# A change to a kernel

A Trainium2 kernel in raw Bass. Each change is traced through the code before it is run; then its result is given, and at the end why.

## The inputs

The reference program's inputs, by name, type and shape:

~~~text
x: float32 [32, 256, 384]
adj: float32 [32, 256, 256]
L0_gnn_Wq: float32 [384, 384]
L0_gnn_Wk: float32 [384, 384]
L0_gnn_Wv: float32 [384, 384]
L0_gnn_bv: float32 [384]
L0_gnn_Wo: float32 [384, 384]
L0_gnn_bo: float32 [384]
L1_gnn_W_left: float32 [2, 384, 384]
L1_gnn_W_right: float32 [2, 384, 384]
L1_gnn_W_lin: float32 [2, 384, 384]
L1_gnn_b_lin: float32 [2, 384]
L1_gnn_ln_a: float32 [2, 384]
L1_gnn_ln_b: float32 [2, 384]
~~~

## The kernel

This version passes the check below. Parts that the changes do not touch are left out, as marked.

~~~python
from contextlib import ExitStack
import concourse.bass as bass
from concourse import mybir
P = 128
F32 = mybir.dt.float32
F32R = mybir.dt.float32r
ALU = mybir.AluOpType
ACT = mybir.ActivationFunctionType
LN_EPS = 1e-5
STD_EPS = 1e-3
SUM_EPS = 1e-10
def at(turn, per_turn, k):
    return turn * per_turn + k
def adj_resnorm_kernel(nc, x, adj, Wq, Wk, Wv, bv, Wo, bo, Wl, Wr, Wlin, b_lin, ln_a, ln_b, out):
    B, N, H = x.shape
    LAYERS = Wl.shape[0]
    HEADS = 12
    HD = H // HEADS
    NT = N // P
    HC = H // P
    PER = P // HD
    PAIRS = HEADS // 2
    SCALE = float(H) ** -0.5
    assert (NT, HC, PER, LAYERS) == (2, 3, 4, 2)
    MATS = [Wq, Wk, Wv, Wo] + [w[l] for l in range(LAYERS) for w in (Wl, Wr, Wlin)]
    Q_, K_, V_, O_ = range(4)
    LEFT, RIGHT, LIN = (lambda l: 4 + 3 * l), (lambda l: 5 + 3 * l), (lambda l: 6 + 3 * l)
    BIAS = [bv, bo] + [b_lin[l] for l in range(LAYERS)]
    BV, BO, BL = 0, 1, 2
    VAL = [0, 128, 224, 352]
    SLOT = [VAL[j] - HD * j for j in range(PER)]
    VW = VAL[-1] + HD
    NSTAGE = 5
    with ExitStack() as ctx:
        def sb(name, shape, dt=F32):
            return ctx.enter_context(nc.sbuf_tensor(name, shape, dt))
        def sem(name):
            return ctx.enter_context(nc.semaphore(name))
# ... lines 39 to 54 left out
        SR = 3 * HD
        v_hi = sb("v_hi", [P, NT, HC, VW], F32R)
        v_lo = sb("v_lo", [P, NT, HC, VW], F32R)
        prob = sb("prob", [P, 2, 2, NT, N])
# ... lines 59 to 62 left out
        rsum = sb("rsum", [P, HEADS, NT])
# ... lines 64 to 80 left out
        cz = sb("cz", [P, NT, H])
        stat_b = sb("stat_b", [P, NT, 8])
        den = sb("den", [P, NT])
        rden = sb("rden", [P, NT])
        std_b = sb("std_b", [P, NT])
        rstd_b = sb("rstd_b", [P, NT])
        def bias_at(first, second, n):
            return (first, second)[n // 2][0:1].rearrange("p a b -> p (a b)")[:, n % 2 * H:(n % 2 + 1) * H]
# ... lines 89 to 92 left out
        bank = [ctx.enter_context(nc.psum_tensor(f"bank{i}", [P, 512], F32)) for i in range(8)]
# ... lines 94 to 115 left out
        qk_lo = sem("qk_lo_done")
# ... lines 117 to 119 left out
        v_lo_s = sem("v_lo_done")
# ... lines 121 to 126 left out
        s_rn = sem("row_factor_ready")
        s_norm = sem("probs_normalised")
# ... lines 129 to 145 left out
        res_kept = sem("x1_residual_kept")
# ... lines 147 to 166 left out
        c_copy = sem("ctx_scaled")
        b_stat = sem("ctx_stats")
        b_aggr = sem("ctx_stats_joined")
        b_var = sem("ctx_var_ready")
        b_std = sem("ctx_std")
        b_stde = sem("ctx_std_plus_eps")
        b_rstd = sem("ctx_rstd")
        z_ready = sem("ctx_normalised")
        f_mul = sem("final_scaled")
        f_add = sem("final_shifted")
        f_res = sem("final_residual_added")
        f_stat = sem("final_stats")
        f_aggr = sem("final_stats_joined")
        f_var = sem("final_var_ready")
        f_rstd = sem("final_rstd")
        f_out = sem("final_ready")
        stored = sem("out_stored")
        LAYER = ["T0", "T1", "M0", "M1", "M2", "L0", "L1", "U0", "U1", "C0", "C1"]
        UNITS = [(l, u) for l in range(LAYERS) for u in LAYER]
        LAST = {"T0": (h_lo_s, 4, 1), "T1": (h_lo_s, 4, 2), "M0": (m_lo_s, 6, 1), "M1": (m_lo_s, 6, 2),
                "M2": (m_lo_s, 6, 3), "L0": (l_lo_s, 4, 1), "L1": (l_lo_s, 4, 2), "U0": (u_mask, 4, 1),
                "U1": (u_mask, 4, 2), "C0": (c_copy, 4, 1), "C1": (c_copy, 4, 2)}
        def b_bank(l, u):
            return bank[5 + UNITS.index((l, u)) % 3]
        def b_bank_free(pe, l, u, tb, first):
            i = UNITS.index((l, u))
            before = [k for k in range(len(UNITS)) if k % 3 == i % 3]
            n = before.index(i)
            pl, pu = UNITS[before[n - 1]]
            s, per, k = LAST[pu]
            if n > 0:
                pe.wait_ge(s, at(tb, per, pl * per // LAYERS + k))
            elif not first:
                pe.wait_ge(s, at(tb - 1, per, pl * per // LAYERS + k))
        def r32(ap):
            return ap.bitcast(F32)
        def v_view(v, n, a):
            o = VAL[2 * a]
            return v[:, n, :, o:o + 160].rearrange("p c (j w) -> p c j w", w=32)[:, :, 0:5:4, :]
        def v_src(n, a):
            return bank[1 + n][:, 0:H].rearrange("p (c j w) -> p c j w", c=HC, w=HD)[:, :, 2 * a:2 * a + 2, :]
        ORDER = [
            "XT", ("QK", 0), ("t", 0), "keep", ("QK", 1), ("m", 0, 0), ("QK", 2), ("m", 0, 1), ("m", 0, 2),
            "V", ("l", 0), ("S", 0), ("u", 0), ("S", 1), ("N", 0), ("e", 0), ("T", 0),
            ("S", 2), ("N", 1), ("PV", 0), ("T", 1), ("c", 0), ("S", 3), ("N", 2), ("z", 0), ("PV", 1), ("T", 2),
            ("t", 1), ("S", 4), ("N", 3), ("m", 1, 0), ("PV", 2), ("m", 1, 1), ("T", 3), ("m", 1, 2), ("l", 1),
            ("S", 5), ("N", 4), ("PV", 3), ("T", 4), ("u", 1), ("N", 5), ("PV", 4), ("e", 1), ("T", 5),
            ("c", 1), ("PV", 5), "AT", ("z", 1), "O", "fin",
        ]
        def steps(do_a, do_b):
            for s in ORDER:
                name = s if isinstance(s, str) else s[0]
                if do_a if name.isupper() else do_b:
                    yield name, (() if isinstance(s, str) else s[1:])
        def turns(eng, body):
            body(0, None, True, False, True, False, True)
            body(1, 0, True, True, False, True, True)
            with eng.Fori(2, B - 1) as t:
                body(t, t - 1, True, True, False, False, True)
            body(B - 1, B - 2, True, True, False, False, False)
            body(None, B - 1, False, True, False, False, False)
        def wait_apart(eng, s, value):
            eng.wait_ge(s, value)
            eng.sem_inc(passed[eng.engine], 1)
        block = ctx.enter_context(nc.Block())
        @block.sync
        def _(sp):
            def load_x(t):
                sp.dma_start(xin[:, :, :], x[t, :, :].rearrange("(n p) h -> p n h", p=P)).then_inc(x_in, 16)
            def load_adj(t):
                sp.dma_start(adj_in[:, :, :], adj[t, :, :].rearrange("(n p) m -> p n m", p=P)).then_inc(adj_ld, 16)
            for i in range(len(MATS) * HC):
                if i >= NSTAGE:
                    sp.wait_ge(s_wt, i - NSTAGE + 1)
                sp.dma_start(wstage[:, i % NSTAGE * H:(i % NSTAGE + 1) * H],
                             MATS[i // HC][i % HC * P:(i % HC + 1) * P, :]).then_inc(s_w[i % NSTAGE], 16)
                if i == 2:
                    load_x(0)
                    load_adj(0)
                if i == NSTAGE - 1:
                    for n, b in enumerate(BIAS):
                        sp.dma_start(bias_raw[n], b.rearrange("(a h) -> a h", a=1)).then_inc(s_bias, 16)
                    sp.dma_start(a_col[:, :], ln_a[0, :].rearrange("(c p) -> p c", p=P),
                                 allow_slow_non_contiguous=True).then_inc(s_col, 16)
                    sp.dma_start(b_col[:, :], ln_b[0, :].rearrange("(c p) -> p c", p=P),
                                 allow_slow_non_contiguous=True).then_inc(s_col, 16)
                    sp.dma_start(a_row[:, :], ln_a[1, :].partition_broadcast(P)).then_inc(s_col, 16)
                    sp.dma_start(b_row[:, :], ln_b[1, :].partition_broadcast(P)).then_inc(s_col, 16)
            sp.wait_ge(s_blo, len(BIAS))
            for n in range(len(BIAS)):
                for part, row in ((bias_hi, SR), (bias_lo, SR + 1)):
                    sp.dma_start(r32(stack[row:row + 1, 0, 2 * n:2 * n + 2, :].rearrange("p a b -> p (a b)")[:, 0:H]),
                                 r32(part[n])).then_inc(s_brow, 16)
            def body(ta, tb, do_a, do_b, first_a, first_b, more):
                for name, arg in steps(do_a, do_b):
                    if name == "XT" and more:
                        sp.wait_ge(xt_full, at(ta, 2, 2))
                        load_x(ta + 1)
                    if name == "QK":
                        c, = arg
                        sp.wait_ge(qk_lo, at(ta, HC, c + 1))
                        part = qk_part[:, c % 2, :, :]
                        for j in range(PER):
                            src = part[HD * j:HD * (j + 1), :, :]
                            h = PER * c + j
                            for r, (a, step) in enumerate(((0, 2), (0, 3), (1, 1))):
                                sp.dma_start(r32(stack[HD * r:HD * (r + 1), :, h, :]),
                                             r32(src[:, a:a + step + 1:step, :])).then_inc(stacked[c], 16)
                    if name == "V":
                        if not first_a:
                            sp.wait_ge(res_kept, at(ta - 1, 1, 1))
                        sp.dma_start(x1[:, :, :], x[ta, :, :].rearrange("(n p) h -> p n h", p=P)).then_inc(x_res, 16)
                    if name == "AT" and more:
                        sp.wait_ge(masks, at(ta, 1, 1))
                        load_adj(ta + 1)
                    if name == "fin":
                        sp.wait_ge(f_out, at(tb, 2, 2))
                        sp.dma_start(out[tb, :, :].rearrange("(n p) h -> p n h", p=P), cz[:, :, :]).then_inc(stored, 16)
            turns(sp, body)
            sp.wait_ge(stored, 16 * B)
        @block.tensor
        def _(pe):
            def mm3(o, lh, ll, rh, rl, start, stop):
                pe.matmul(o, lh, rh, start=start, stop=False)
                pe.matmul(o, lh, rl, start=False, stop=False)
                return pe.matmul(o, ll, rh, start=False, stop=stop)
            def bias(o, n, start):
                return pe.matmul(o, stack[SR:SR + 2, 1, 0, 0:P],
                                 stack[SR:SR + 2, 0, 2 * n:2 * n + 2, :].rearrange("p a b -> p (a b)")[:, 0:H],
                                 start=start, stop=False)
# ... lines 297 to 308 left out
            def body(ta, tb, do_a, do_b, first_a, first_b, more):
                for name, arg in steps(do_a, do_b):
# ... lines 311 to 320 left out
                    if name == "QK":
# ... lines 322 to 328 left out
                        b = bank[(2, 3, 0)[m]]
# ... lines 330 to 335 left out
                    if name == "V":
                        for n in range(NT):
                            if n == 1:
                                pe.wait_ge(qk_lo, at(ta, HC, 1))
                            o = bank[1 + n][:, 0:H]
# ... lines 341 to 345 left out
                    if name == "S":
                        for h in (2 * arg[0], 2 * arg[0] + 1):
                            if h % PER == 0:
                                pe.wait_ge(stacked[h // PER], at(ta, 16 * 3 * PER, 16 * 3 * PER))
                            if h == 0:
                                pe.wait_ge(qk_lo, at(ta, HC, HC))
                            elif h == 1:
                                pe.wait_ge(v_lo_s, at(ta, 2 * NT, 2))
                            else:
# ... lines 355 to 360 left out
                    if name == "T":
                        g, = arg
                        pe.wait_ge(s_norm, at(ta, PAIRS, g + 1))
                        for i in range(2):
                            h = 2 * g + i
                            if h == 0:
                                pe.wait_ge(v_lo_s, at(ta, 2 * NT, 4))
                            elif h >= 2:
# ... lines 369 to 408 left out
                    if name == "t":
# ... lines 410 to 437 left out
                    if name == "l":
# ... lines 439 to 460 left out
                    if name == "c":
# ... lines 462 to 473 left out
        def _(act):
            for i in range(len(MATS) * HC):
                act.wait_ge(s_wt, i + 1)
                act.activation(w_hi[:, i // HC, :, i % HC * P:(i % HC + 1) * P],
                               bank[i % 4][:, 0:H].rearrange("p (c o) -> p c o", c=HC), ACT.Copy,
                               scale=0.5 * SCALE if i // HC == Q_ else 1.0).then_inc(s_whi, 1)
            def body(ta, tb, do_a, do_b, first_a, first_b, more):
                for name, arg in steps(do_a, do_b):
# ... lines 482 to 489 left out
                    if name == "QK":
# ... lines 491 to 496 left out
                        act.activation(qk_part[:, m % 2, 0:3:2, :],
                                       bank[(2, 3, 0)[m]][:, :].rearrange("p (a n) -> p a n", a=2),
# ... lines 499 to 541 left out
                    if name == "AT":
                        act.wait_ge(at_full, at(ta, 1, 1))
                        if not first_a:
                            act.wait_ge(u_adj, at(ta - 1, LAYERS, LAYERS))
                        act.activation(adjT[:, :, :], bank[2][:, :].rearrange("p (k n) -> p k n", k=NT),
                                       ACT.Copy).then_inc(at_done, 1)
                    if name == "t":
# ... lines 549 to 575 left out
                    if name == "l":
                        l, = arg
                        if l > 0 or not first_b:
                            act.wait_ge(c_full, at(tb, 4, 2) if l > 0 else at(tb - 1, 4, 4))
                        for n in range(NT):
                            act.wait_ge(l_full, at(tb, 4, 2 * l + n + 1))
# ... lines 582 to 591 left out
                    if name == "e":
                        l, = arg
                        act.wait_ge(u_adj, at(tb, LAYERS, l + 1))
                        act.wait_ge(u_full, at(tb, 4, 2 * l + 2))
                        act.activation(e_hi, ex[:, :, :], ACT.Copy).then_inc(e_hi_s, 1)
                    if name == "c":
                        l, = arg
                        if l == 0 and not first_b:
                            act.wait_ge(stored, at(tb - 1, 16, 16))
                        if l == 1:
                            act.wait_ge(t_full, at(tb, 4, 4))
# ... lines 603 to 608 left out
        def _(dve):
            dve.memset(r32(stack[SR:P, 1, 0, 0:P]), 1.0).then_inc(s_zero, 1)
# ... lines 611 to 616 left out
            for i in range(len(MATS) * HC):
                dst = slice(i % HC * P, (i % HC + 1) * P)
                dve.wait_ge(s_whi, i + 1)
                dve.scalar_tensor_tensor(out=w_lo[:, i // HC, :, dst],
                                         in0=bank[i % 4][:, 0:H].rearrange("p (c o) -> p c o", c=HC),
                                         scalar=0.5 * SCALE if i // HC == Q_ else 1.0,
                                         in1=r32(w_hi[:, i // HC, :, dst]),
                                         op0=ALU.mult, op1=ALU.subtract).then_inc(s_wlo, 1)
            def body(ta, tb, do_a, do_b, first_a, first_b, more):
                for name, arg in steps(do_a, do_b):
# ... lines 627 to 632 left out
                    if name == "QK":
                        m, = arg
                        dve.wait_ge(qk_hi, at(ta, HC, m + 1))
                        dve.tensor_tensor(qk_part[:, m % 2, 1:4:2, :],
                                          bank[(2, 3, 0)[m]][:, :].rearrange("p (a n) -> p a n", a=2),
                                          r32(qk_part[:, m % 2, 0:3:2, :]), ALU.subtract).then_inc(qk_lo, 1)
                    if name == "V":
                        for n in range(NT):
# ... lines 641 to 659 left out
                    if name == "N":
# ... lines 661 to 665 left out
                        dve.scalar_tensor_tensor(out=rsum[:, hs, :], in0=asum[:, hs, :], scalar=0.0,
                                                 in1=rsum[:, hs, :], op0=ALU.not_equal,
                                                 op1=ALU.mult).then_inc(s_rn, 1)
                    if name == "T":
                        g, = arg
# ... lines 671 to 680 left out
                    if name == "O":
# ... lines 682 to 692 left out
                        dve.tensor_scalar(rstd_a[:, :], stat_a[:, :, 7], LN_EPS, None,
                                          ALU.add).then_inc(a_var, 1)
                        dve.wait_ge(a_rstd, at(ta, 1, 1))
                        for n in range(NT):
                            dve.tensor_scalar(x1[:, n, :], x1[:, n, :], stat_a[:, n, 6:7], rstd_a[:, n:n + 1],
                                              ALU.subtract, ALU.mult).then_inc(x1_ready, 1)
                    if name == "t":
                        l, = arg
# ... lines 701 to 716 left out
                    if name == "m":
                        l, u = arg
                        dve.wait_ge(m_hi_s, at(tb, 6, 3 * l + u + 1))
                        dve.tensor_tensor(m_lo[:, 2 * u:2 * u + 2, :],
                                          b_bank(l, f"M{u}")[:, :].rearrange("p (c n) -> p c n", c=2),
                                          r32(m_hi[:, 2 * u:2 * u + 2, :]), ALU.subtract).then_inc(m_lo_s, 1)
                    if name == "l":
                        l, = arg
# ... lines 725 to 745 left out
                    if name == "e":
                        l, = arg
                        dve.wait_ge(e_hi_s, at(tb, 2, l + 1))
                        dve.tensor_tensor(e_lo, ex[:, :, :], r32(e_hi), ALU.subtract).then_inc(e_lo_s, 1)
                    if name == "c":
                        l, = arg
                        for n in range(NT):
# ... lines 753 to 757 left out
                            dve.wait_ge(c_den, at(tb, 4, 2 * l + n + 1))
                            dve.reciprocal(rden[:, n:n + 1], den[:, n:n + 1]).then_inc(c_rden, 1)
                    if name == "z":
                        l, = arg
                        for n in range(NT):
                            dve.wait_ge(c_copy, at(tb, 4, 2 * l + n + 1))
                            dve.bn_stats(stat_b[:, n, 0:6], cz[:, n, :]).then_inc(b_stat, 1)
                        wait_apart(dve, b_stat, at(tb, 4, 2 * l + 2))
                        for n in range(NT):
                            dve.bn_aggr(stat_b[:, n, 6:8], stat_b[:, n, 0:6]).then_inc(b_aggr, 1)
                        dve.wait_ge(b_aggr, at(tb, 4, 2 * l + 2))
                        dve.tensor_scalar(std_b[:, :], stat_b[:, :, 7], H / (H - 1.0), None,
                                          ALU.mult).then_inc(b_var, 1)
                        dve.wait_ge(b_std, at(tb, 2, l + 1))
                        dve.tensor_scalar(std_b[:, :], std_b[:, :], STD_EPS, None, ALU.add).then_inc(b_stde, 1)
                        dve.wait_ge(b_stde, at(tb, 2, l + 1))
                        dve.reciprocal(rstd_b[:, :], std_b[:, :]).then_inc(b_rstd, 1)
                        dve.wait_ge(b_rstd, at(tb, 2, l + 1))
                        for n in range(NT):
                            dve.tensor_scalar(cz[:, n, :], cz[:, n, :], stat_b[:, n, 6:7], rstd_b[:, n:n + 1],
                                              ALU.subtract, ALU.mult).then_inc(z_ready, 1)
                    if name == "fin":
                        dve.wait_ge(res_kept, at(tb, 1, 1))
                        for n in range(NT):
                            dve.wait_ge(f_add, at(tb, NT, n + 1))
                            dve.scalar_tensor_tensor(out=cz[:, n, :], in0=cz[:, n, :], scalar=0.0,
                                                     in1=x1_res[:, n, :], op0=ALU.max,
                                                     op1=ALU.add).then_inc(f_res, 1)
                        for n in range(NT):
                            dve.wait_ge(f_res, at(tb, NT, n + 1))
                            dve.bn_stats(stat_b[:, n, 0:6], cz[:, n, :]).then_inc(f_stat, 1)
                        wait_apart(dve, f_stat, at(tb, NT, NT))
                        for n in range(NT):
                            dve.bn_aggr(stat_b[:, n, 6:8], stat_b[:, n, 0:6]).then_inc(f_aggr, 1)
                        dve.wait_ge(f_aggr, at(tb, NT, NT))
                        dve.tensor_scalar(std_b[:, :], stat_b[:, :, 7], LN_EPS, None,
                                          ALU.add).then_inc(f_var, 1)
                        dve.wait_ge(f_rstd, at(tb, 1, 1))
                        for n in range(NT):
                            dve.tensor_scalar(cz[:, n, :], cz[:, n, :], stat_b[:, n, 6:7], std_b[:, n:n + 1],
                                              ALU.subtract, ALU.mult).then_inc(f_out, 1)
            turns(dve, body)
        @block.gpsimd
        def _(pool):
            pool.memset(ident[:, :], 0.0).then_inc(s_id, 1)
            pool.wait_ge(s_id, 1)
            pool.affine_select(out=ident[:, :], in_=ident[:, :], compare_op=ALU.not_equal, fill=1.0, base=0,
                               pattern=[[-1, P]], channel_multiplier=1).then_inc(s_id, 1)
            pool.memset(power[:, 0, :], -0.5).then_inc(s_pow, 1)
            pool.memset(power[:, 1, :], 0.5).then_inc(s_pow, 1)
            pool.wait_ge(s_pow, 2)
            pool.memset(r32(v_hi[:, :, :, :]), 0.0).then_inc(s_zero, 1)
            pool.memset(r32(v_lo[:, :, :, :]), 0.0).then_inc(s_zero, 1)
            pool.memset(r32(l_hi[:, :, H:H + 2]), 1.0).then_inc(s_zero, 1)
            pool.memset(r32(l_lo[:, :, H:H + 2]), 0.0).then_inc(s_zero, 1)
            pool.wait_ge(s_col, 64)
            def body(ta, tb, do_a, do_b, first_a, first_b, more):
                for name, arg in steps(do_a, do_b):
                    if name == "N":
                        g, = arg
                        wait_apart(pool, s_rn, at(ta, PAIRS, g + 1))
                        for i in range(2):
                            for n in range(NT):
                                p = prob[:, g % 2, i, n, :]
                                ins = pool.tensor_scalar(p, p, rsum[:, 2 * g + i, n:n + 1], None, ALU.mult)
                        ins.then_inc(s_norm, 1)
                    if name == "AT":
                        pool.wait_ge(at_done, at(ta, 1, 1))
                        if not first_a:
                            wait_apart(pool, u_mask, at(ta - 1, 4, 4))
                        for o, src, cm, st, base, w in (
                                (mask[:, 0, 0:P], adjT[:, 0, 0:P], 1, -1, 0, P),
                                (mask[:, 0, P:3 * P], adj_in[:, 0, :], -1, 1, -1, N),
                                (mask[:, 1, 0:2 * P], adjT[:, 1, :], 1, -1, P, N),
                                (mask[:, 1, 2 * P:3 * P], adj_in[:, 1, P:N], -1, 1, -1, P)):
                            ins = pool.affine_select(out=o, in_=src, compare_op=ALU.is_ge, fill=0.0, base=base,
                                                     pattern=[[st, w]], channel_multiplier=cm)
                        ins.then_inc(masks, 1)
                    if name == "O":
                        pool.wait_ge(a_var, at(ta, 1, 1))
                        pool.tensor_tensor(rstd_a[:, :], rstd_a[:, :], power[:, 0, :], ALU.pow).then_inc(a_rstd, 1)
                    if name == "z":
                        l, = arg
                        pool.wait_ge(b_var, at(tb, 2, l + 1))
                        pool.tensor_tensor(std_b[:, :], std_b[:, :], power[:, 1, :], ALU.pow).then_inc(b_std, 1)
                    if name == "keep":
                        pool.wait_ge(t_full, at(tb, 4, 2))
                        if not first_b:
                            wait_apart(pool, f_res, at(tb - 1, NT, NT))
                        pool.tensor_copy(x1_res[:, :, :], x1[:, :, :]).then_inc(res_kept, 1)
                    if name == "e":
                        l, = arg
                        pool.wait_ge(u_exp, at(tb, 4, 2 * l + 2))
                        pool.tensor_tensor(ex[:, :, :], ex[:, :, :], adjT[:, :, :], ALU.mult).then_inc(u_adj, 1)
                    if name == "fin":
                        for n in range(NT):
                            pool.wait_ge(z_ready, at(tb, 4, 2 + n + 1))
                            pool.tensor_tensor(cz[:, n, :], cz[:, n, :], a_row[:, :], ALU.mult).then_inc(f_mul, 1)
                            pool.wait_ge(f_mul, at(tb, NT, n + 1))
                            pool.tensor_tensor(cz[:, n, :], cz[:, n, :], b_row[:, :], ALU.add).then_inc(f_add, 1)
                        pool.wait_ge(f_var, at(tb, 1, 1))
                        pool.tensor_tensor(std_b[:, :], std_b[:, :], power[:, 0, :], ALU.pow).then_inc(f_rstd, 1)
            turns(pool, body)
_INS = ["x", "adj", "L0_gnn_Wq", "L0_gnn_Wk", "L0_gnn_Wv", "L0_gnn_bv", "L0_gnn_Wo", "L0_gnn_bo",
        "L1_gnn_W_left", "L1_gnn_W_right", "L1_gnn_W_lin", "L1_gnn_b_lin", "L1_gnn_ln_a", "L1_gnn_ln_b"]
_OUTS = [((32, 256, 384), "float32")]
def kernel(**inputs):
# ... lines 865 to 870 left out
    for name in _INS:
        a = _np.ascontiguousarray(inputs[name])
        arrays[f"in_{name}_dram"] = a
        args.append(nc.dram_tensor(f"in_{name}_dram", a.shape, _mybir.dt.from_np(a.dtype), kind="ExternalInput").ap())
    for i, (shape, dtype) in enumerate(_OUTS):
        dt = _mybir.dt.from_np(_np.dtype(dtype))
        args.append(nc.dram_tensor(f"out_{i}_dram", shape, dt, kind="ExternalOutput").ap())
# ... lines 878 to 882 left out
~~~

## The check

Each version is built for the chip and then run in the instruction-level simulator with its race detector on. The run must end, and the outputs must be finite and agree with the reference within bounds. A version can fail by a data race, a semaphore race, a deadlock, NaN or inf, wrong values, a read of memory that it has not written, or a refusal by the build. The simulator fills memory that was never written with NaN and refuses most reads of bytes that still belong to an earlier tile.

## Change 1, to the kernel above

~~~diff
--- before.py
+++ after.py
@@ -181,8 +181,21 @@
         f_rstd = sem("final_rstd")
         f_out = sem("final_ready")
         stored = sem("out_stored")
-        LAYER = ["T0", "T1", "M0", "M1", "M2", "L0", "L1", "U0", "U1", "C0", "C1"]
-        UNITS = [(l, u) for l in range(LAYERS) for u in LAYER]
+        A_STEPS = {"XT", "QK", "V", "S", "N", "T", "PV", "AT", "O", "LN"}
+        B_STEPS = {"keep", "ht", "m", "lin", "u", "e", "ctx", "z"}
+        C_STEPS = {"zc", "affine", "residual", "store"}
+        ORDER = [
+            ("XT",), ("QK", 0), ("zc",), ("QK", 1), ("affine",), ("ht", 0), ("QK", 2), ("residual",), ("keep",),
+            ("m", 0, 0), ("S", 0), ("store",), ("m", 0, 1), ("m", 0, 2), ("V",), ("S", 1), ("N", 0),
+            ("u", 0), ("T", 0), ("lin", 0), ("S", 2), ("N", 1), ("PV", 0), ("e", 0), ("T", 1),
+            ("ctx", 0), ("S", 3), ("N", 2), ("PV", 1), ("z", 0), ("T", 2),
+            ("ht", 1), ("m", 1, 0), ("S", 4), ("N", 3), ("PV", 2), ("T", 3), ("m", 1, 1), ("m", 1, 2),
+            ("S", 5), ("N", 4), ("PV", 3), ("T", 4), ("lin", 1), ("N", 5), ("PV", 4), ("T", 5), ("u", 1),
+            ("e", 1), ("PV", 5), ("AT",), ("O",), ("ctx", 1), ("LN",),
+        ]
+        HELD = {"ht": ("T0", "T1"), "lin": ("L0", "L1"), "u": ("U0", "U1"), "ctx": ("C0", "C1")}
+        UNITS = [(l[0], u) for name, *l in ORDER if name in B_STEPS
+                 for u in ([f"M{l[1]}"] if name == "m" else HELD.get(name, ()))]
         LAST = {"T0": (h_lo_s, 4, 1), "T1": (h_lo_s, 4, 2), "M0": (m_lo_s, 6, 1), "M1": (m_lo_s, 6, 2),
                 "M2": (m_lo_s, 6, 3), "L0": (l_lo_s, 4, 1), "L1": (l_lo_s, 4, 2), "U0": (u_mask, 4, 1),
                 "U1": (u_mask, 4, 2), "C0": (c_copy, 4, 1), "C1": (c_copy, 4, 2)}
@@ -204,27 +217,20 @@
             o = VAL[2 * a]
             return v[:, n, :, o:o + 160].rearrange("p c (j w) -> p c j w", w=32)[:, :, 0:5:4, :]
         def v_src(n, a):
-            return bank[1 + n][:, 0:H].rearrange("p (c j w) -> p c j w", c=HC, w=HD)[:, :, 2 * a:2 * a + 2, :]
-        ORDER = [
-            "XT", ("QK", 0), ("t", 0), "keep", ("QK", 1), ("m", 0, 0), ("QK", 2), ("m", 0, 1), ("m", 0, 2),
-            "V", ("l", 0), ("S", 0), ("u", 0), ("S", 1), ("N", 0), ("e", 0), ("T", 0),
-            ("S", 2), ("N", 1), ("PV", 0), ("T", 1), ("c", 0), ("S", 3), ("N", 2), ("z", 0), ("PV", 1), ("T", 2),
-            ("t", 1), ("S", 4), ("N", 3), ("m", 1, 0), ("PV", 2), ("m", 1, 1), ("T", 3), ("m", 1, 2), ("l", 1),
-            ("S", 5), ("N", 4), ("PV", 3), ("T", 4), ("u", 1), ("N", 5), ("PV", 4), ("e", 1), ("T", 5),
-            ("c", 1), ("PV", 5), "AT", ("z", 1), "O", "fin",
-        ]
-        def steps(do_a, do_b):
-            for s in ORDER:
-                name = s if isinstance(s, str) else s[0]
-                if do_a if name.isupper() else do_b:
-                    yield name, (() if isinstance(s, str) else s[1:])
+            return bank[2 + n][:, 0:H].rearrange("p (c j w) -> p c j w", c=HC, w=HD)[:, :, 2 * a:2 * a + 2, :]
+        def steps(ta, tb, tc):
+            for name, *arg in ORDER:
+                t = ta if name in A_STEPS else tb if name in B_STEPS else tc
+                if t is not None:
+                    yield name, arg
         def turns(eng, body):
-            body(0, None, True, False, True, False, True)
-            body(1, 0, True, True, False, True, True)
+            body(0, None, None, True, True, True)
+            body(1, 0, None, False, True, True)
             with eng.Fori(2, B - 1) as t:
-                body(t, t - 1, True, True, False, False, True)
-            body(B - 1, B - 2, True, True, False, False, False)
-            body(None, B - 1, False, True, False, False, False)
+                body(t, t - 1, t - 2, False, False, True)
+            body(B - 1, B - 2, B - 3, False, False, False)
+            body(None, B - 1, B - 2, False, False, False)
+            body(None, None, B - 1, False, False, False)
         def wait_apart(eng, s, value):
             eng.wait_ge(s, value)
             eng.sem_inc(passed[eng.engine], 1)
@@ -257,8 +263,8 @@
                 for part, row in ((bias_hi, SR), (bias_lo, SR + 1)):
                     sp.dma_start(r32(stack[row:row + 1, 0, 2 * n:2 * n + 2, :].rearrange("p a b -> p (a b)")[:, 0:H]),
                                  r32(part[n])).then_inc(s_brow, 16)
-            def body(ta, tb, do_a, do_b, first_a, first_b, more):
-                for name, arg in steps(do_a, do_b):
+            def body(ta, tb, tc, first_a, first_b, more):
+                for name, arg in steps(ta, tb, tc):
                     if name == "XT" and more:
                         sp.wait_ge(xt_full, at(ta, 2, 2))
                         load_x(ta + 1)
@@ -279,9 +285,9 @@
                     if name == "AT" and more:
                         sp.wait_ge(masks, at(ta, 1, 1))
                         load_adj(ta + 1)
-                    if name == "fin":
-                        sp.wait_ge(f_out, at(tb, 2, 2))
-                        sp.dma_start(out[tb, :, :].rearrange("(n p) h -> p n h", p=P), cz[:, :, :]).then_inc(stored, 16)
+                    if name == "store":
+                        sp.wait_ge(f_out, at(tc, 2, 2))
+                        sp.dma_start(out[tc, :, :].rearrange("(n p) h -> p n h", p=P), cz[:, :, :]).then_inc(stored, 16)
             turns(sp, body)
             sp.wait_ge(stored, 16 * B)
         @block.tensor
@@ -306,8 +312,8 @@
             pe.wait_ge(s_wlo, len(MATS) * HC)
             pe.wait_ge(s_brow, 16 * 2 * len(BIAS))
             pe.wait_ge(s_zero, 5)
-            def body(ta, tb, do_a, do_b, first_a, first_b, more):
-                for name, arg in steps(do_a, do_b):
+            def body(ta, tb, tc, first_a, first_b, more):
+                for name, arg in steps(ta, tb, tc):
                     if name == "XT":
                         pe.wait_ge(x_in, at(ta, 16, 16))
                         for u, cs in enumerate(((0, 1), (2,))):
@@ -326,7 +332,7 @@
                             pe.wait_ge(xt_lo, at(ta, 2, 2))
                         if m == 1 and not first_a:
                             pe.wait_ge(pt_lo_s, at(ta - 1, HEADS, HEADS))
-                        b = bank[(2, 3, 0)[m]]
+                        b = bank[(2, 3, 1)[m]]
                         for half, w in enumerate((Q_, K_)):
                             for c in range(HC):
                                 mm = mm3(b[:, half * N:(half + 1) * N],
@@ -335,9 +341,8 @@
                         mm.then_inc(qk_full, 1)
                     if name == "V":
                         for n in range(NT):
-                            if n == 1:
-                                pe.wait_ge(qk_lo, at(ta, HC, 1))
-                            o = bank[1 + n][:, 0:H]
+                            pe.wait_ge(qk_lo, at(ta, HC, n + 1))
+                            o = bank[2 + n][:, 0:H]
                             bias(o, BV, True)
                             for c in range(HC):
                                 mm = mm3(o, xo_hi[:, c, n * P:(n + 1) * P], xo_lo[:, c, n * P:(n + 1) * P],
@@ -347,11 +352,9 @@
                         for h in (2 * arg[0], 2 * arg[0] + 1):
                             if h % PER == 0:
                                 pe.wait_ge(stacked[h // PER], at(ta, 16 * 3 * PER, 16 * 3 * PER))
-                            if h == 0:
+                            if h == 1:
                                 pe.wait_ge(qk_lo, at(ta, HC, HC))
-                            elif h == 1:
-                                pe.wait_ge(v_lo_s, at(ta, 2 * NT, 2))
-                            else:
+                            elif h >= 2:
                                 pe.wait_ge(s_neg, at(ta, 2 * HEADS, 2 * (h - 1)))
                             for n in range(NT):
                                 mm = pe.matmul(bank[h % 2][:, n * N:(n + 1) * N],
@@ -363,9 +366,9 @@
                         pe.wait_ge(s_norm, at(ta, PAIRS, g + 1))
                         for i in range(2):
                             h = 2 * g + i
-                            if h == 0:
-                                pe.wait_ge(v_lo_s, at(ta, 2 * NT, 4))
-                            elif h >= 2:
+                            if g == 0:
+                                pe.wait_ge(v_lo_s, at(ta, 2 * NT, 2 * i + 2))
+                            else:
                                 pe.wait_ge(pt_lo_s, at(ta, HEADS, h - 1))
                             for kt in range(NT):
                                 for n in range(NT):
@@ -406,7 +409,7 @@
                                 mm = mm3(o, xo_hi[:, c, n * P:(n + 1) * P], xo_lo[:, c, n * P:(n + 1) * P],
                                          w_hi[:, O_, c, :], w_lo[:, O_, c, :], False, c == HC - 1)
                             mm.then_inc(o_full, 1)
-                    if name == "t":
+                    if name == "ht":
                         l, = arg
                         src = x1 if l == 0 else cz
                         if l == 0:
@@ -435,7 +438,7 @@
                                          w_hi[:, w, c, m * P:(m + 1) * P], w_lo[:, w, c, m * P:(m + 1) * P],
                                          h_hi[:, c, :], h_lo[:, c, :], c == 0, c == HC - 1)
                         mm.then_inc(m_full, 1)
-                    if name == "l":
+                    if name == "lin":
                         l, = arg
                         for n in range(NT):
                             b_bank_free(pe, l, f"L{n}", tb, first_b)
@@ -458,7 +461,7 @@
                                              m_lo[:, side * HC + c, js], h_hi[:, c, lo:hi], h_lo[:, c, lo:hi],
                                              c == 0, c == HC - 1)
                             mm.then_inc(u_full, 1)
-                    if name == "c":
+                    if name == "ctx":
                         l, = arg
                         pe.wait_ge(e_lo_s, at(tb, 2, l + 1))
                         pe.wait_ge(l_lo_s, at(tb, 4, 2 * l + 2))
@@ -477,8 +480,8 @@
                 act.activation(w_hi[:, i // HC, :, i % HC * P:(i % HC + 1) * P],
                                bank[i % 4][:, 0:H].rearrange("p (c o) -> p c o", c=HC), ACT.Copy,
                                scale=0.5 * SCALE if i // HC == Q_ else 1.0).then_inc(s_whi, 1)
-            def body(ta, tb, do_a, do_b, first_a, first_b, more):
-                for name, arg in steps(do_a, do_b):
+            def body(ta, tb, tc, first_a, first_b, more):
+                for name, arg in steps(ta, tb, tc):
                     if name == "XT":
                         if not first_a:
                             act.wait_ge(o_full, at(ta - 1, NT, NT))
@@ -495,7 +498,7 @@
                         if m == 2:
                             act.wait_ge(stacked[0], at(ta, 16 * 3 * PER, 16 * 3 * PER))
                         act.activation(qk_part[:, m % 2, 0:3:2, :],
-                                       bank[(2, 3, 0)[m]][:, :].rearrange("p (a n) -> p a n", a=2),
+                                       bank[(2, 3, 1)[m]][:, :].rearrange("p (a n) -> p a n", a=2),
                                        ACT.Copy).then_inc(qk_hi, 1)
                     if name == "V":
                         if not first_a:
@@ -545,7 +548,7 @@
                             act.wait_ge(u_adj, at(ta - 1, LAYERS, LAYERS))
                         act.activation(adjT[:, :, :], bank[2][:, :].rearrange("p (k n) -> p k n", k=NT),
                                        ACT.Copy).then_inc(at_done, 1)
-                    if name == "t":
+                    if name == "ht":
                         l, = arg
                         for u, w in enumerate((2, 1)):
                             act.wait_ge(t_full, at(tb, 4, 2 * l + u + 1))
@@ -573,7 +576,7 @@
                         act.activation(m_hi[:, 2 * u:2 * u + 2, :],
                                        b_bank(l, f"M{u}")[:, :].rearrange("p (c n) -> p c n", c=2),
                                        ACT.Copy).then_inc(m_hi_s, 1)
-                    if name == "l":
+                    if name == "lin":
                         l, = arg
                         if l > 0 or not first_b:
                             act.wait_ge(c_full, at(tb, 4, 2) if l > 0 else at(tb - 1, 4, 4))
@@ -594,7 +597,7 @@
                         act.wait_ge(u_adj, at(tb, LAYERS, l + 1))
                         act.wait_ge(u_full, at(tb, 4, 2 * l + 2))
                         act.activation(e_hi, ex[:, :, :], ACT.Copy).then_inc(e_hi_s, 1)
-                    if name == "c":
+                    if name == "ctx":
                         l, = arg
                         if l == 0 and not first_b:
                             act.wait_ge(stored, at(tb - 1, 16, 16))
@@ -607,6 +610,23 @@
             turns(act, body)
         @block.vector
         def _(dve):
+            def normalise(t, l):
+                for n in range(NT):
+                    dve.wait_ge(c_copy, at(t, 4, 2 * l + n + 1))
+                    dve.bn_stats(stat_b[:, n, 0:6], cz[:, n, :]).then_inc(b_stat, 1)
+                wait_apart(dve, b_stat, at(t, 4, 2 * l + 2))
+                for n in range(NT):
+                    dve.bn_aggr(stat_b[:, n, 6:8], stat_b[:, n, 0:6]).then_inc(b_aggr, 1)
+                dve.wait_ge(b_aggr, at(t, 4, 2 * l + 2))
+                dve.tensor_scalar(std_b[:, :], stat_b[:, :, 7], H / (H - 1.0), None, ALU.mult).then_inc(b_var, 1)
+                dve.wait_ge(b_std, at(t, 2, l + 1))
+                dve.tensor_scalar(std_b[:, :], std_b[:, :], STD_EPS, None, ALU.add).then_inc(b_stde, 1)
+                dve.wait_ge(b_stde, at(t, 2, l + 1))
+                dve.reciprocal(rstd_b[:, :], std_b[:, :]).then_inc(b_rstd, 1)
+                dve.wait_ge(b_rstd, at(t, 2, l + 1))
+                for n in range(NT):
+                    dve.tensor_scalar(cz[:, n, :], cz[:, n, :], stat_b[:, n, 6:7], rstd_b[:, n:n + 1],
+                                      ALU.subtract, ALU.mult).then_inc(z_ready, 1)
             dve.memset(r32(stack[SR:P, 1, 0, 0:P]), 1.0).then_inc(s_zero, 1)
             dve.wait_ge(s_bias, 16 * len(BIAS))
             for n in range(len(BIAS)):
@@ -622,8 +642,8 @@
                                          scalar=0.5 * SCALE if i // HC == Q_ else 1.0,
                                          in1=r32(w_hi[:, i // HC, :, dst]),
                                          op0=ALU.mult, op1=ALU.subtract).then_inc(s_wlo, 1)
-            def body(ta, tb, do_a, do_b, first_a, first_b, more):
-                for name, arg in steps(do_a, do_b):
+            def body(ta, tb, tc, first_a, first_b, more):
+                for name, arg in steps(ta, tb, tc):
                     if name == "XT":
                         for u, w in enumerate((2, 1)):
                             dve.wait_ge(xt_hi, at(ta, 2, u + 1))
@@ -634,7 +654,7 @@
                         m, = arg
                         dve.wait_ge(qk_hi, at(ta, HC, m + 1))
                         dve.tensor_tensor(qk_part[:, m % 2, 1:4:2, :],
-                                          bank[(2, 3, 0)[m]][:, :].rearrange("p (a n) -> p a n", a=2),
+                                          bank[(2, 3, 1)[m]][:, :].rearrange("p (a n) -> p a n", a=2),
                                           r32(qk_part[:, m % 2, 0:3:2, :]), ALU.subtract).then_inc(qk_lo, 1)
                     if name == "V":
                         for n in range(NT):
@@ -666,6 +686,12 @@
                         dve.scalar_tensor_tensor(out=rsum[:, hs, :], in0=asum[:, hs, :], scalar=0.0,
                                                  in1=rsum[:, hs, :], op0=ALU.not_equal,
                                                  op1=ALU.mult).then_inc(s_rn, 1)
+                        dve.wait_ge(s_rn, at(ta, PAIRS, g + 1))
+                        for i in range(2):
+                            for n in range(NT):
+                                p = prob[:, g % 2, i, n, :]
+                                ins = dve.tensor_scalar(p, p, rsum[:, 2 * g + i, n:n + 1], None, ALU.mult)
+                        ins.then_inc(s_norm, 1)
                     if name == "T":
                         g, = arg
                         for i in range(2):
@@ -692,11 +718,12 @@
                         dve.wait_ge(a_aggr, at(ta, NT, NT))
                         dve.tensor_scalar(rstd_a[:, :], stat_a[:, :, 7], LN_EPS, None,
                                           ALU.add).then_inc(a_var, 1)
+                    if name == "LN":
                         dve.wait_ge(a_rstd, at(ta, 1, 1))
                         for n in range(NT):
                             dve.tensor_scalar(x1[:, n, :], x1[:, n, :], stat_a[:, n, 6:7], rstd_a[:, n:n + 1],
                                               ALU.subtract, ALU.mult).then_inc(x1_ready, 1)
-                    if name == "t":
+                    if name == "ht":
                         l, = arg
                         for u, w in enumerate((2, 1)):
                             hs = slice(2 * u, 2 * u + w)
@@ -720,7 +747,7 @@
                         dve.tensor_tensor(m_lo[:, 2 * u:2 * u + 2, :],
                                           b_bank(l, f"M{u}")[:, :].rearrange("p (c n) -> p c n", c=2),
                                           r32(m_hi[:, 2 * u:2 * u + 2, :]), ALU.subtract).then_inc(m_lo_s, 1)
-                    if name == "l":
+                    if name == "lin":
                         l, = arg
                         for n in range(NT):
                             dve.wait_ge(l_hi_s, at(tb, 4, 2 * l + n + 1))
@@ -747,7 +774,7 @@
                         l, = arg
                         dve.wait_ge(e_hi_s, at(tb, 2, l + 1))
                         dve.tensor_tensor(e_lo, ex[:, :, :], r32(e_hi), ALU.subtract).then_inc(e_lo_s, 1)
-                    if name == "c":
+                    if name == "ctx":
                         l, = arg
                         for n in range(NT):
                             dve.wait_ge(c_full, at(tb, 4, 2 * l + n + 1))
@@ -758,41 +785,27 @@
                             dve.wait_ge(c_den, at(tb, 4, 2 * l + n + 1))
                             dve.reciprocal(rden[:, n:n + 1], den[:, n:n + 1]).then_inc(c_rden, 1)
                     if name == "z":
-                        l, = arg
-                        for n in range(NT):
-                            dve.wait_ge(c_copy, at(tb, 4, 2 * l + n + 1))
-                            dve.bn_stats(stat_b[:, n, 0:6], cz[:, n, :]).then_inc(b_stat, 1)
-                        wait_apart(dve, b_stat, at(tb, 4, 2 * l + 2))
-                        for n in range(NT):
-                            dve.bn_aggr(stat_b[:, n, 6:8], stat_b[:, n, 0:6]).then_inc(b_aggr, 1)
-                        dve.wait_ge(b_aggr, at(tb, 4, 2 * l + 2))
-                        dve.tensor_scalar(std_b[:, :], stat_b[:, :, 7], H / (H - 1.0), None,
-                                          ALU.mult).then_inc(b_var, 1)
-                        dve.wait_ge(b_std, at(tb, 2, l + 1))
-                        dve.tensor_scalar(std_b[:, :], std_b[:, :], STD_EPS, None, ALU.add).then_inc(b_stde, 1)
-                        dve.wait_ge(b_stde, at(tb, 2, l + 1))
-                        dve.reciprocal(rstd_b[:, :], std_b[:, :]).then_inc(b_rstd, 1)
-                        dve.wait_ge(b_rstd, at(tb, 2, l + 1))
-                        for n in range(NT):
-                            dve.tensor_scalar(cz[:, n, :], cz[:, n, :], stat_b[:, n, 6:7], rstd_b[:, n:n + 1],
-                                              ALU.subtract, ALU.mult).then_inc(z_ready, 1)
-                    if name == "fin":
-                        dve.wait_ge(res_kept, at(tb, 1, 1))
-                        for n in range(NT):
-                            dve.wait_ge(f_add, at(tb, NT, n + 1))
+                        normalise(tb, 0)
+                    if name == "zc":
+                        normalise(tc, 1)
+                    if name == "residual":
+                        dve.wait_ge(res_kept, at(tc, 1, 1))
+                        for n in range(NT):
+                            dve.wait_ge(f_add, at(tc, NT, n + 1))
                             dve.scalar_tensor_tensor(out=cz[:, n, :], in0=cz[:, n, :], scalar=0.0,
                                                      in1=x1_res[:, n, :], op0=ALU.max,
                                                      op1=ALU.add).then_inc(f_res, 1)
                         for n in range(NT):
-                            dve.wait_ge(f_res, at(tb, NT, n + 1))
+                            dve.wait_ge(f_res, at(tc, NT, n + 1))
                             dve.bn_stats(stat_b[:, n, 0:6], cz[:, n, :]).then_inc(f_stat, 1)
-                        wait_apart(dve, f_stat, at(tb, NT, NT))
+                        wait_apart(dve, f_stat, at(tc, NT, NT))
                         for n in range(NT):
                             dve.bn_aggr(stat_b[:, n, 6:8], stat_b[:, n, 0:6]).then_inc(f_aggr, 1)
-                        dve.wait_ge(f_aggr, at(tb, NT, NT))
+                        dve.wait_ge(f_aggr, at(tc, NT, NT))
                         dve.tensor_scalar(std_b[:, :], stat_b[:, :, 7], LN_EPS, None,
                                           ALU.add).then_inc(f_var, 1)
-                        dve.wait_ge(f_rstd, at(tb, 1, 1))
+                    if name == "store":
+                        dve.wait_ge(f_rstd, at(tc, 1, 1))
                         for n in range(NT):
                             dve.tensor_scalar(cz[:, n, :], cz[:, n, :], stat_b[:, n, 6:7], std_b[:, n:n + 1],
                                               ALU.subtract, ALU.mult).then_inc(f_out, 1)
@@ -811,16 +824,8 @@
             pool.memset(r32(l_hi[:, :, H:H + 2]), 1.0).then_inc(s_zero, 1)
             pool.memset(r32(l_lo[:, :, H:H + 2]), 0.0).then_inc(s_zero, 1)
             pool.wait_ge(s_col, 64)
-            def body(ta, tb, do_a, do_b, first_a, first_b, more):
-                for name, arg in steps(do_a, do_b):
-                    if name == "N":
-                        g, = arg
-                        wait_apart(pool, s_rn, at(ta, PAIRS, g + 1))
-                        for i in range(2):
-                            for n in range(NT):
-                                p = prob[:, g % 2, i, n, :]
-                                ins = pool.tensor_scalar(p, p, rsum[:, 2 * g + i, n:n + 1], None, ALU.mult)
-                        ins.then_inc(s_norm, 1)
+            def body(ta, tb, tc, first_a, first_b, more):
+                for name, arg in steps(ta, tb, tc):
                     if name == "AT":
                         pool.wait_ge(at_done, at(ta, 1, 1))
                         if not first_a:
@@ -836,9 +841,8 @@
                     if name == "O":
                         pool.wait_ge(a_var, at(ta, 1, 1))
                         pool.tensor_tensor(rstd_a[:, :], rstd_a[:, :], power[:, 0, :], ALU.pow).then_inc(a_rstd, 1)
-                    if name == "z":
-                        l, = arg
-                        pool.wait_ge(b_var, at(tb, 2, l + 1))
+                    if name in ("z", "zc"):
+                        pool.wait_ge(b_var, at(tb, 2, 1) if name == "z" else at(tc, 2, 2))
                         pool.tensor_tensor(std_b[:, :], std_b[:, :], power[:, 1, :], ALU.pow).then_inc(b_std, 1)
                     if name == "keep":
                         pool.wait_ge(t_full, at(tb, 4, 2))
@@ -849,13 +853,14 @@
                         l, = arg
                         pool.wait_ge(u_exp, at(tb, 4, 2 * l + 2))
                         pool.tensor_tensor(ex[:, :, :], ex[:, :, :], adjT[:, :, :], ALU.mult).then_inc(u_adj, 1)
-                    if name == "fin":
-                        for n in range(NT):
-                            pool.wait_ge(z_ready, at(tb, 4, 2 + n + 1))
+                    if name == "affine":
+                        for n in range(NT):
+                            pool.wait_ge(z_ready, at(tc, 4, 2 + n + 1))
                             pool.tensor_tensor(cz[:, n, :], cz[:, n, :], a_row[:, :], ALU.mult).then_inc(f_mul, 1)
-                            pool.wait_ge(f_mul, at(tb, NT, n + 1))
+                            pool.wait_ge(f_mul, at(tc, NT, n + 1))
                             pool.tensor_tensor(cz[:, n, :], cz[:, n, :], b_row[:, :], ALU.add).then_inc(f_add, 1)
-                        pool.wait_ge(f_var, at(tb, 1, 1))
+                    if name == "residual":
+                        pool.wait_ge(f_var, at(tc, 1, 1))
                         pool.tensor_tensor(std_b[:, :], std_b[:, :], power[:, 0, :], ALU.pow).then_inc(f_rstd, 1)
             turns(pool, body)
 _INS = ["x", "adj", "L0_gnn_Wq", "L0_gnn_Wk", "L0_gnn_Wv", "L0_gnn_bv", "L0_gnn_Wo", "L0_gnn_bo",
~~~

### Trace

1. Hunks in the diff's order.
- `ORDER` is rebuilt with sets A/B/C; `UNITS` now follows `ORDER`. Banks 5 to 7.
- `v_src` moves from banks 1, 2 to 2, 3; `steps` and `turns` carry ta, tb, tc.
- SP: `fin` becomes `store` with tc (`f_out`, `stored`, `cz`).
- PE: QK's third bank 0 becomes 1; V goes to banks 2, 3 with waits on `qk_lo`; S and T get new `v_lo_s`/`qk_lo` waits; steps are renamed.
- ACT: QK bank and step names.
- DVE: `normalise` helper; N now scales `prob` and increments `s_norm`; LN is split from O; `zc`, `residual`, `store`.
- Pool: N removed; `zc`, `affine`, `residual`.

2. Construction. `for name, *l in ORDER if name in B_STEPS`: `keep`, `e` and `z` give `HELD.get(name, ())`, so `l[0]` is not evaluated for them. `yield name, arg` gives a list, which `g, = arg` unpacks. All five bodies take `(ta, tb, tc, first_a, first_b, more)`, matching the six values in `turns`. Every step maps to one set.

3. Turns. B=32: (0,-,-), (1,0,-), loop t=2..30 with (t,t-1,t-2), (31,30,29), (-,31,30), (-,-,31). Each of A, B and C runs 32 times, so `sp.wait_ge(stored, 16 * B)` is met.

4. UNITS. The order is T0 0, T1 1, M0 to M2 2-4, U0 5, U1 6, L0 7, L1 8, C0 9, C1 10, then layer 1 as T 11, 12, M 13-15, L 16, 17, U 18, 19, C 20, 21. PE issues in that order.
- Unit 9 (C0) waits unit 6: `u_mask` 4tb+2. Unit 11 waits L1: `l_lo_s` 4tb+2. Unit 13 waits C1: `c_copy` 4tb+2.
- Wrap: unit 0 waits 21, `c_copy` 4(tb-1)+4; unit 1 waits 19, `u_mask` 4(tb-1)+4; unit 2 waits 20, `c_copy` 4(tb-1)+3.
Each value belongs to an earlier step, so neither an early reuse nor a cycle arises.

5. Does moving `u` before `lin` in layer 0 lose a wait? Formerly U0's bank predecessor was M2 (`m_lo_s` 3); now it is M0 (`m_lo_s` 1). Whether PE's `u` also waits for all of `m_lo` is in lines left out; that cannot be settled here.
For `e`, ACT waits `u_full`, which no longer implies that `lin` has read `h_hi`. But ACT runs `lin` first, with `act.wait_ge(l_full, ...)` for both n, and ACT is a strict FIFO by the Trainium skill's TensorE page. Even an `e_hi` sharing `h_hi` would be safe.
For `ex`, ACT's `u` now precedes the `c_full` wait in `lin`. ACT's `ht` has already waited `t_full`, which follows PE's previous `ctx` and its `e_lo_s` wait. Closed.

6. Banks 0 to 3 on the A side. QK 0, 1, 2 use 2, 3, 1.
- V n=0 writes bank 2 after `qk_lo` ta*3+1; n=1 writes bank 3 after ta*3+2. DVE's subtract, the last reader, increments `qk_lo`.
- S h=0 writes bank 0 with no `qk_lo` wait: QK no longer uses bank 0. Formerly QK 2 wrote bank 0 and V wrote bank 1, with only earlier waits in front; both QK 2 and S 0 still stand behind the XT/QK 0 waits and `ht` 0's step.
- S h=1 waits `qk_lo` ta*3+3 for bank 1; h>=2 waits `s_neg` as before.
- T h=0 waits `v_lo_s` 4ta+2 and h=1 waits 4ta+4. Formerly h=0 waited 4 (V1 in bank 2), so T uses banks 2 and 3 alternately; h>=2 keeps `pt_lo_s`.
- QK 1 now precedes `ht` 0, losing any shelter from that step's wait. It keeps `pt_lo_s` at(ta-1, 12, 12), the release of T's head 11 in bank 3.
PV 0 stands after T 0, so `v_lo_s` 4 covers `v_hi` and `v_lo` too. No PSUM conflict is visible.

7. S 0 before V. S reads `stack`, guarded by `stacked[0]` = 192ta+192. SP issues those copies in QK 0, ahead of `store` and V. No dependence on V remains.

8. N on DVE. DVE writes `rsum` and increments `s_rn`, then waits `s_rn` 6ta+g+1 before using `rsum` as a pointer scalar. The Trainium skill (VectorE) says same-engine order alone does not protect such a scalar; the wait closes it. ACT's writes of `prob` reached Pool only through `s_rn`, hence through waits DVE made itself, so DVE sees them. The last of four scalings increments `s_norm`; the queue is FIFO. Only DVE increments `s_norm` now. Operands are fp32 SBUF, start partition 0, legal for a tensor scalar.

9. `cz` across turns. Turn 2: `zc` for tc=0 waits `c_copy` 3, 4 from turn 1's `ctx` 1. `affine` waits `z_ready` 3, 4; `residual` waits `f_add`; `store` writes after `f_rstd`, and the DMA waits `f_out` 2. `ctx` 0 for tb=1 waits `stored` at(0,16,16)=16, produced earlier in the same turn. In turn 1, `first_b` skips that, rightly: nothing was stored. `ctx` 1 waits `t_full` 4tb+4 before overwriting `cz`. Order holds in turns 31, 32 and 33 as well.

10. `stat_b`, `std_b`. For turn t, `zc` uses `b_stat` 4(t-2)+3, 4 and `b_var` 2(t-2)+2; then `z` uses 4(t-1)+1, 2 and 2(t-1)+1. Consecutive, no skipped value. `z` overwrites `std_b` after `store`, ordered through `f_out`, `stored` and `c_copy`; Pool's power was waited through `f_rstd`.

11. `x1`, `x1_res`. `keep` for tb waits `t_full` 4tb+2 and `f_res` at(tb-1): tb-1 equals tc, whose residual stands before it. SP's reload at V waits `res_kept` at(ta-1). LN's `x1_ready` comes at the turn's end; `ht` 0 reads it next turn. `stat_a` and `rstd_a` are rewritten only by the next O, later on DVE.

12. Could a cycle arise? SP's `store` needs `f_out`, which needs DVE past S 0; S 0 needs `stacked[0]` and `qk_lo` 3, issued before `store`. `AT` waits `u_mask` 4 and `u_adj` 2 from `u` 1 and `e` 1, both earlier. LN waits `a_rstd` from Pool's O, after AT. All printed waits point backwards in `ORDER`, so no cycle is found.

13. Weighing. Body and kernel are partly left out. The riskiest new accesses are V in banks 2 and 3, closed by `pe.wait_ge(qk_lo, at(ta, HC, n + 1))`, and `ctx` 0 over `cz`, closed by `act.wait_ge(stored, at(tb - 1, 16, 16))`. The remaining exposure is PE's `u` wait on `m_lo`, where a race would appear if it is absent. The forecast is a pass.

Verdict before the run: it passes the check (chance of passing: 77 in 100).

### Result

The version passed the check.

## Why change 1 passed

A near version deadlocked:

~~~text
DeadlockException: Deadlock detected!
simulate(): machine quiescent with 52 timeline(s) still parked — deadlock:
  core 0 I-214: parked on SemWait { wait: SyncWait { sync_type: semaphore, id: 157, ant_name: Some("masks_made"), wait_mode: sem_ge_imm, wait_value: Some(2), wait_reg: None }, receive_overhead_ns: 0 }
  core 0 I-3326: parked on SemWait { wait: SyncWait { sync_type: semaphore, id: 171, ant_name: Some("u_halves_added"), wait_mode: sem_ge_imm, wait_value: Some(1), wait_reg: None }, receive_overhead_ns: 8 }
[cut]
~~~

From that version to this one:

~~~diff
--- before.py
+++ after.py
@@ -182,6 +182,19 @@
         f_out = sem("final_ready")
         stored = sem("out_stored")
-        LAYER = ["T0", "T1", "M0", "M1", "M2", "L0", "L1", "U0", "U1", "C0", "C1"]
-        UNITS = [(l, u) for l in range(LAYERS) for u in LAYER]
+        A_STEPS = {"XT", "QK", "V", "S", "N", "T", "PV", "AT", "O", "LN"}
+        B_STEPS = {"keep", "ht", "m", "lin", "u", "e", "ctx", "z"}
+        C_STEPS = {"zc", "affine", "residual", "store"}
+        ORDER = [
+            ("XT",), ("QK", 0), ("zc",), ("QK", 1), ("affine",), ("ht", 0), ("QK", 2), ("residual",), ("keep",),
+            ("m", 0, 0), ("S", 0), ("store",), ("m", 0, 1), ("m", 0, 2), ("V",), ("S", 1), ("N", 0),
+            ("u", 0), ("T", 0), ("lin", 0), ("S", 2), ("N", 1), ("PV", 0), ("e", 0), ("T", 1),
+            ("ctx", 0), ("S", 3), ("N", 2), ("PV", 1), ("z", 0), ("T", 2),
+            ("ht", 1), ("m", 1, 0), ("S", 4), ("N", 3), ("PV", 2), ("T", 3), ("m", 1, 1), ("m", 1, 2),
+            ("S", 5), ("N", 4), ("PV", 3), ("T", 4), ("lin", 1), ("N", 5), ("PV", 4), ("T", 5), ("u", 1),
+            ("e", 1), ("PV", 5), ("AT",), ("O",), ("ctx", 1), ("LN",),
+        ]
+        HELD = {"ht": ("T0", "T1"), "lin": ("L0", "L1"), "u": ("U0", "U1"), "ctx": ("C0", "C1")}
+        UNITS = [(l[0], u) for name, *l in ORDER if name in B_STEPS
+                 for u in ([f"M{l[1]}"] if name == "m" else HELD.get(name, ()))]
         LAST = {"T0": (h_lo_s, 4, 1), "T1": (h_lo_s, 4, 2), "M0": (m_lo_s, 6, 1), "M1": (m_lo_s, 6, 2),
                 "M2": (m_lo_s, 6, 3), "L0": (l_lo_s, 4, 1), "L1": (l_lo_s, 4, 2), "U0": (u_mask, 4, 1),
@@ -206,16 +219,4 @@
         def v_src(n, a):
             return bank[2 + n][:, 0:H].rearrange("p (c j w) -> p c j w", c=HC, w=HD)[:, :, 2 * a:2 * a + 2, :]
-        A_STEPS = {"XT", "QK", "V", "S", "N", "T", "PV", "AT", "O", "LN"}
-        B_STEPS = {"keep", "ht", "m", "lin", "u", "e", "ctx", "z"}
-        C_STEPS = {"zc", "affine", "residual", "store"}
-        ORDER = [
-            ("XT",), ("QK", 0), ("zc",), ("QK", 1), ("affine",), ("ht", 0), ("QK", 2), ("residual",), ("keep",),
-            ("m", 0, 0), ("S", 0), ("store",), ("m", 0, 1), ("m", 0, 2), ("V",), ("S", 1), ("N", 0),
-            ("u", 0), ("T", 0), ("lin", 0), ("S", 2), ("N", 1), ("PV", 0), ("e", 0), ("T", 1),
-            ("ctx", 0), ("S", 3), ("N", 2), ("PV", 1), ("z", 0), ("T", 2),
-            ("ht", 1), ("m", 1, 0), ("S", 4), ("N", 3), ("PV", 2), ("T", 3), ("m", 1, 1), ("m", 1, 2),
-            ("S", 5), ("N", 4), ("PV", 3), ("T", 4), ("lin", 1), ("N", 5), ("PV", 4), ("T", 5), ("u", 1),
-            ("e", 1), ("PV", 5), ("AT",), ("O",), ("ctx", 1), ("LN",),
-        ]
         def steps(ta, tb, tc):
             for name, *arg in ORDER:
~~~

PE takes its steps in `ORDER`, and `b_bank_free` makes each unit wait for the last reader of the unit before it on the same bank in `UNITS`: three places earlier, or, for the first three units of an item, the previous item's last unit on that bank. The two lists must therefore agree. `ORDER` puts `("u", 0)` before `("lin", 0)`, against the old `LAYER`. This version builds `UNITS` with `for name, *l in ORDER if name in B_STEPS`, so layer 0 has U0, U1 at 5, 6 and L0, L1 at 7, 8. Their predecessors are M0, M1, M2 and U0, all already issued.

The near version kept `LAYER`, with L0 at 5 and U1 at 8. In the second turn U1 would wait `l_lo_s` at 1, which only `lin` 0 can produce, and `lin` 0 stands behind U1 on PE. That is a cycle, by the code.

The message fits but does not name the pair. `u_halves_added` awaited at 1 is likely the first such count, which never came. `masks_made` awaited at 2 is likely the wait at `at(ta, 1, 1)` with ta = 1, the first turn with a B item. On that reading both are downstream of U1. The passing kernel before the change also used `LAYER`, but its `ORDER` ran `("l", 0)` before `("u", 0)` and `("l", 1)` before `("u", 1)`, so the lists agreed.

On a chip. No chip run of this version is shown, and a pass in the simulator leaves that open.

The trace in hindsight. The forecast was right. Step 4 decided it: the recount of units 0 to 21 and of the wrap waits is correct, and it closes the cycle that the near version hit, though step 13 ranks other accesses as riskier.

Step 11 is false in "rewritten only by the next O, later on DVE": Pool's `O` also rewrites `rstd_a`, behind `a_var`, so the order still holds.

Step 5 left PE's `u` wait on `m_lo` open; the clean simulator run settles that doubt for the simulator only. Step 6 inferred T's banks, step 8 how `prob` reaches DVE, and step 12 DVE's work at S, all from left-out lines.

To carry over. When a change reorders the steps of an engine that rotates PSUM banks through a separate unit list, check that the list follows the new issue order, so that each unit's bank predecessor is issued before it.
